# Start-up and pipeline reordering of the blur and binary-convolution kernel: input loads, pad clearing, a split first-group transpose, band loads and step order

A Trainium2 kernel in raw Bass, reviewed for correctness before it was run.

## The reference

~~~python
import numpy as np
import jax
import jax.numpy as jnp
def _softmax(x, axis=-1):
    return jax.nn.softmax(x, axis=axis)
def _gelu(x):
    return jax.nn.gelu(x, approximate=True)
def _silu(x):
    return jax.nn.silu(x)
def _sigmoid(x):
    return jax.nn.sigmoid(x)
def _layernorm(x, axis=-1, eps=1e-05):
    m = jnp.mean(x, axis=axis, keepdims=True)
    v = jnp.var(x, axis=axis, keepdims=True)
    return (x - m) / jnp.sqrt(v + eps)
def _scatter_add(tgt, idx, src, axis=0):
    return tgt.at[idx].add(src)
def _segment_sum(src, seg, n):
    return jax.ops.segment_sum(src, seg, n)
kernel_name = 'mk_conv_seq_d2_conv_nchw64_r4_80fe60'
def setup_inputs(seed: int=0):
    np.random.seed(seed)
    _w = jnp.asarray
    def _rec_inputs():
        import jax
        import jax.numpy as jnp
        _gk = jax.random.key(seed)
        x = 1.508e-05 + 1 * jax.random.normal(jax.random.fold_in(_gk, 1), (16, 16, 64, 64), jnp.float32)
        return x
    x = _rec_inputs()
    def _L0_conv_setup():
        import jax, jax.numpy as jnp
        import numpy as np
        from jax import lax
        D = 2
        SIGMA = 2.0
        K = 9
        CH = 16
        PAD = (K - 1) // 2
        STRIDE = 1
        def make_gaussian_filter(sigma, k, channels):
            mean = (k - 1) / 2.0
            c = jnp.arange(k, dtype=jnp.float32) - mean
            g1 = jnp.exp(-c ** 2 / (2.0 * sigma ** 2))
            f = g1[:, None] * g1[None, :]
            f = f / jnp.sum(f)
            return jnp.broadcast_to(f[None, None], (channels, 1, k, k))
        def _blur(x, filt, groups):
            return lax.conv_general_dilated(x, filt, window_strides=(STRIDE, STRIDE), padding=[(PAD, PAD), (PAD, PAD)], dimension_numbers=('NCHW', 'OIHW', 'NCHW'), feature_group_count=groups)
        key = jax.random.key(seed)
        x = jax.random.normal(key, (16, CH, 64, 64), dtype=jnp.float32)
        filt = make_gaussian_filter(SIGMA, K, CH)
        return {'x': x, 'filt': filt}
    _L0_conv_all = _L0_conv_setup()
    _L0_conv_in = {k: v for k, v in _L0_conv_all.items() if k in ('filt',)}
    del _L0_conv_all
    def _L1_conv_setup():
        import jax, jax.numpy as jnp
        import numpy as np
        OUT_CHN, IN_CHN, K = (16, 16, 3)
        STRIDE, PADDING = (1, 1)
        def binary_activation(x):
            out_forward = jnp.sign(x)
            m1 = (x < -1).astype(jnp.float32)
            m2 = (x < 0).astype(jnp.float32)
            m3 = (x < 1).astype(jnp.float32)
            out1 = -1.0 * m1 + (x * x + 2.0 * x) * (1.0 - m1)
            out2 = out1 * m2 + (-x * x + 2.0 * x) * (1.0 - m2)
            out3 = out2 * m3 + 1.0 * (1.0 - m3)
            return jax.lax.stop_gradient(out_forward) - jax.lax.stop_gradient(out3) + out3
        def binarize_weights(weights):
            w = weights.reshape(OUT_CHN, IN_CHN, K, K)
            scale = jnp.mean(jnp.abs(w), axis=(1, 2, 3), keepdims=True)
            scale = jax.lax.stop_gradient(scale)
            bw_no_grad = scale * jnp.sign(w)
            clipped = jnp.clip(w, -1.0, 1.0)
            return jax.lax.stop_gradient(bw_no_grad) - jax.lax.stop_gradient(clipped) + clipped
        key = jax.random.key(seed)
        kx, kw = jax.random.split(key)
        x = jax.random.normal(kx, (16, 16, 56, 56), dtype=jnp.float32)
        weights = jax.random.uniform(kw, (OUT_CHN * IN_CHN * K * K, 1), dtype=jnp.float32) * 0.001
        return {'x': x, 'weights': weights}
    _L1_conv_all = _L1_conv_setup()
    _L1_conv_in = {k: v for k, v in _L1_conv_all.items() if k in ('weights',)}
    del _L1_conv_all
    return {'x': x, 'L0_conv_filt': _L0_conv_in['filt'], 'L1_conv_weights': _L1_conv_in['weights']}
def reference(x, L0_conv_filt, L1_conv_weights):
    import jax
    import jax.numpy as jnp
    def _L0_conv_ref(x, filt):
        import jax, jax.numpy as jnp
        import numpy as np
        from jax import lax
        D = 2
        SIGMA = 2.0
        K = 9
        CH = 16
        PAD = (K - 1) // 2
        STRIDE = 1
        def make_gaussian_filter(sigma, k, channels):
            mean = (k - 1) / 2.0
            c = jnp.arange(k, dtype=jnp.float32) - mean
            g1 = jnp.exp(-c ** 2 / (2.0 * sigma ** 2))
            f = g1[:, None] * g1[None, :]
            f = f / jnp.sum(f)
            return jnp.broadcast_to(f[None, None], (channels, 1, k, k))
        def _blur(x, filt, groups):
            return lax.conv_general_dilated(x, filt, window_strides=(STRIDE, STRIDE), padding=[(PAD, PAD), (PAD, PAD)], dimension_numbers=('NCHW', 'OIHW', 'NCHW'), feature_group_count=groups)
        y = _blur(x, filt, CH)
        ones = jnp.ones((1, 1) + x.shape[2:], dtype=x.dtype)
        w = _blur(ones, filt[:1], 1)
        return y / w
    def _L1_conv_ref(x, weights):
        import jax, jax.numpy as jnp
        import numpy as np
        OUT_CHN, IN_CHN, K = (16, 16, 3)
        STRIDE, PADDING = (1, 1)
        def binary_activation(x):
            out_forward = jnp.sign(x)
            m1 = (x < -1).astype(jnp.float32)
            m2 = (x < 0).astype(jnp.float32)
            m3 = (x < 1).astype(jnp.float32)
            out1 = -1.0 * m1 + (x * x + 2.0 * x) * (1.0 - m1)
            out2 = out1 * m2 + (-x * x + 2.0 * x) * (1.0 - m2)
            out3 = out2 * m3 + 1.0 * (1.0 - m3)
            return jax.lax.stop_gradient(out_forward) - jax.lax.stop_gradient(out3) + out3
        def binarize_weights(weights):
            w = weights.reshape(OUT_CHN, IN_CHN, K, K)
            scale = jnp.mean(jnp.abs(w), axis=(1, 2, 3), keepdims=True)
            scale = jax.lax.stop_gradient(scale)
            bw_no_grad = scale * jnp.sign(w)
            clipped = jnp.clip(w, -1.0, 1.0)
            return jax.lax.stop_gradient(bw_no_grad) - jax.lax.stop_gradient(clipped) + clipped
        bw = binarize_weights(weights)
        xa = binary_activation(x)
        y = jax.lax.conv_general_dilated(xa, bw, window_strides=(STRIDE, STRIDE), padding=[(PADDING, PADDING), (PADDING, PADDING)], dimension_numbers=('NCHW', 'OIHW', 'NCHW'))
        return y
    def _gn(v, G=32, eps=1e-05):
        B_, C_, H_, W_ = v.shape
        g = v.reshape(B_, G, C_ // G, H_, W_)
        m = jnp.mean(g, axis=(2, 3, 4), keepdims=True)
        s = jnp.var(g, axis=(2, 3, 4), keepdims=True)
        return ((g - m) / jnp.sqrt(s + eps)).reshape(v.shape)
    def _ln_c(v, eps=1e-06):
        m = jnp.mean(v, axis=1, keepdims=True)
        s = jnp.var(v, axis=1, keepdims=True)
        return (v - m) / jnp.sqrt(s + eps)
    def _ln_t(v, eps=1e-05):
        m = jnp.mean(v, axis=-1, keepdims=True)
        s = jnp.var(v, axis=-1, keepdims=True)
        return (v - m) / jnp.sqrt(s + eps)
    def _to_tokens(v):
        B_, C_, H_, W_ = v.shape
        return v.reshape(B_, C_, H_ * W_).transpose(0, 2, 1)
    def _from_tokens(t, like):
        B_, C_, H_, W_ = like.shape
        return t.transpose(0, 2, 1).reshape(B_, C_, H_, W_)
    x = _L0_conv_ref(x, L0_conv_filt)
    x = _L1_conv_ref(x, L1_conv_weights)
    return x
_drawn_inputs = setup_inputs
def setup_inputs(seed=0):
    import zlib
    import numpy as np
    out = dict(_drawn_inputs(seed))
    spreads = {}
    factors = {}
    for name, (base, spread) in spreads.items():
        noise = np.random.default_rng([zlib.crc32(name.encode()), seed]).standard_normal(out[name].shape)
        drawn = base * np.exp(spread * noise) if base else spread * noise
        out[name] = jnp.asarray(drawn.astype(out[name].dtype))
    for name, factor in factors.items():
        out[name] = (out[name] * factor).astype(out[name].dtype)
    return out
~~~

## The kernel before

This version passed the check below.

~~~python
import concourse.bass as bass
from concourse import mybir
from contextlib import ExitStack
def blur_binary_conv(nc, x, filt, weights, out):
    f32, i32, f8 = mybir.dt.float32, mybir.dt.int32, mybir.dt.float8e4
    ALU, ACT, AX = mybir.AluOpType, mybir.ActivationFunctionType, mybir.AxisListType
    B, C, H, W = x.shape
    K1 = filt.shape[2]
    K2 = 3
    CO = out.shape[1]
    PAD1 = K1 // 2
    S = 8
    NT = H // S
    NI = NT + 1
    SR, RQ = 2, 4
    GROUPS = C // 4
    PAIRS = C // 2
    HALVES = 2
    TH = NT // HALVES
    N = TH * NT * B
    STEPS = HALVES * GROUPS
    ROWS1 = 2 * S + S - 1
    ROW0 = S - 1
    PITCH = ROWS1 * S * 2
    TABLE = S * PITCH
    SLOTS = S + 2
    RUN = N // 4
    SLOT = 2 * S * RUN
    PAIR = SLOTS * SLOT
    R2, Q2 = 4, 2
    WINDOWS = 4
    GB = 4
    KINDS = 3
    MAIN, FROM_ABOVE, FROM_BELOW = range(KINDS)
    WLEN = KINDS * WINDOWS * 128
    RING, Y_RING = 4, 3
    SHARE = 5
    WARM_UP = 34
    COQ = 4
    table = nc.dram_tensor("filter_table", (C * TABLE,), f32)
    sign_words = nc.dram_tensor("sign_words", (HALVES * PAIRS * PAIR,), f32)
    weight_words = nc.dram_tensor("weight_words", (C * R2 * Q2 * WLEN // 4,), f32)
    ctx = ExitStack()
    with ctx:
        def sb(name, shape, dt):
            return ctx.enter_context(nc.sbuf_tensor(name, shape, dt))
        def sem(name):
            return ctx.enter_context(nc.semaphore(name))
        filt_sb = sb("filt_sb", [C, K1, K1], f32)
        table_sb = sb("table_sb", [C, S, ROWS1, S, 2], f32)
        w_in = sb("w_in", [C, CO, K2, K2], f32)
        w_out = sb("w_out", [128, C * K2 * K2], f32)
        w_abs = sb("w_abs", [128, C * K2 * K2], f32)
        w_sum = sb("w_sum", [128, 1], f32)
        scale = sb("scale", [128, 1], f32)
        w_rows = sb("w_rows", [C, R2, Q2, KINDS, WINDOWS, 128], f8)
        w_band = sb("w_band", [128, KINDS, WINDOWS, 128], f8)
        zeros = sb("zeros", [HALVES * PAIRS, SLOT], f32)
        x_raw = sb("x_raw", [128, GROUPS, NI, RQ, W], f32)
        x_edge = sb("x_edge", [128, GROUPS, 2, NI, RQ, S], f32)
        x_t = sb("x_t", [128, GROUPS, NI, NI, 32], f32)
        bands = sb("bands", [128, 2 * GROUPS, 2, 64, 2], f32)
        idle = sb("idle", [128, N], mybir.dt.bfloat16)
        ones_raw = sb("ones_raw", [128, 2, RQ, S], f32)
        ones_cols = sb("ones_cols", [128, 2, 32], f32)
        ones_t = sb("ones_t", [128, NI, NI], f32)
        flip_cols = sb("flip_cols", [128, NT * NT], i32)
        flip = sb("flip", [128, HALVES, TH * NT, B // 4], i32)
        sg = sb("sg", [128, HALVES, PAIRS, N], f8)
        taps = sb("taps", [128, HALVES, GB, 4, N], f8)
        y_cols = sb("y_cols", [128, Y_RING, N], f32)
        y_sb = sb("y_sb", [128, HALVES, CO // COQ, 2, S, W], f32)
        ps_a = [[ctx.enter_context(nc.psum_tensor(f"ps_a{a}{i}", [128, N], f32)) for i in range(2)]
                for a in range(2)]
        ps_b = [ctx.enter_context(nc.psum_tensor(f"ps_b{i}", [128, N], f32)) for i in range(RING)]
        filt_loaded, w_loaded = sem("filt_loaded"), sem("w_loaded")
        table_zeroed, table_filled, table_stored = sem("table_zeroed"), sem("table_filled"), sem("table_stored")
        pads_zeroed, edges_zeroed, edges_ready = sem("pads_zeroed"), sem("edges_zeroed"), sem("edges_ready")
        x_loaded = [sem(f"x_loaded{G}") for G in range(GROUPS)]
        x_loaded_pool = sem("x_loaded_pool")
        bands_loaded = [sem(f"bands_loaded{G}") for G in range(GROUPS)]
        tiles_ready = sem("tiles_ready")
        ones_set, ones_cut, ones_turned, ones_filled, ones_ready = (
            sem("ones_set"), sem("ones_cut"), sem("ones_turned"), sem("ones_filled"), sem("ones_ready"))
        idle_zeroed = sem("idle_zeroed")
        norm_done, flip_cols_ready, flip_ready = sem("norm_done"), sem("flip_cols_ready"), sem("flip_ready")
        abs_ready, sum_ready, scale_ready = sem("abs_ready"), sem("sum_ready"), sem("scale_ready")
        w_rows_zeroed, w_signs_placed, w_rows_ready = (
            sem("w_rows_zeroed"), sem("w_signs_placed"), sem("w_rows_ready"))
        w_rows_stored, w_band_loaded = sem("w_rows_stored"), sem("w_band_loaded")
        zeros_ready, slots_zeroed = sem("zeros_ready"), sem("slots_zeroed")
        sums_done, signs_taken, signs_ready = sem("sums_done"), sem("signs_taken"), sem("signs_ready")
        signs_stored = [sem(f"signs_stored{s}") for s in range(STEPS)]
        taps_loaded = [sem(f"taps_loaded{h}") for h in range(HALVES)]
        y_summed, y_scaled, y_turned = sem("y_summed"), sem("y_scaled"), sem("y_turned")
        sp_stored, act_stored, pool_stored = sem("sp_stored"), sem("act_stored"), sem("pool_stored")
        block = ctx.enter_context(nc.Block())
        def group(h, g):
            return [(h, g, j) for j in range(2)]
        SEAM = group(0, 0) + group(0, 1) + group(0, 2)
        LATE = group(0, 3) + [b for g in range(GB) for b in group(1, g)]
        BANKS = SEAM + LATE
        ORDER = [(0, 0), (1, 0), (0, 1), (1, 1), (0, 2), (0, 3), (1, 2), (1, 3)]
        def step(h, G):
            return ORDER.index((h, G))
        def load_x(eng, G, a, sr, u):
            p = 64 * a + 32 * sr
            first = 1 if sr == 0 else 0
            eng.dma_start(x_raw[p + u:p + 32:2, G, first:first + NT].rearrange("i t r w -> i t (r w)"),
                          bass.AP(x.tensor, ((4 * G + 2 * a + u) * H + RQ * (1 - sr)) * W,
                                  [[C * H * W, B], [S * W, NT], [1, RQ * W]])
                          ).then_inc(x_loaded_pool if (G, a) == (0, 1) else x_loaded[G], 16)
        def wait_x(eng, G):
            if G == 0:
                eng.wait_ge(x_loaded[0], 16 * 4)
                eng.wait_ge(x_loaded_pool, 16 * 4)
            else:
                eng.wait_ge(x_loaded[G], 16 * 8)
        def filter_column(k, d):
            o = 2 * (k % 4) + k // 4
            q, x0, x1 = (slice(0, o + 1), S - o, K1) if d else (slice(o, S), 0, S - o)
            return (table_sb[:, q, ROW0:ROW0 + K1, k, d], filt_sb[:, :, x0:x1].rearrange("c y x -> c x y"))
        def load_bands(eng, G):
            for u in range(2):
                for a in range(2):
                    eng.dma_start(bands[64 * a:64 * a + 64, 2 * G + u].rearrange("k r m d -> k (r m d)"),
                                  bass.AP(table, (4 * G + 2 * a + u) * TABLE,
                                          [[2 * S, S], [PITCH, S], [1, 256]])).then_inc(bands_loaded[G], 16)
        def store_signs(eng, h, G, a):
            for u in range(2):
                eng.dma_start(bass.AP(sign_words, (h * PAIRS + 2 * G + a) * PAIR + SLOT + u * S * RUN,
                                      [[SLOT, S], [RUN, S], [1, RUN]]),
                              sg[64 * u:64 * u + 64, h, 2 * G + a].bitcast(f32)
                              ).then_inc(signs_stored[step(h, G)], 16)
        def load_taps(eng, h, G):
            eng.wait_ge(signs_stored[step(h, G)], 16 * 4)
            for a in range(2):
                p = 16 * (2 * G + a)
                eng.dma_start(taps[p:p + 16, h].rearrange("k g j n -> k g (j n)").bitcast(f32),
                              bass.AP(sign_words, (h * PAIRS + 2 * G + a) * PAIR,
                                      [[4 * RUN, 16], [2 * SLOT, GB], [1, 4 * RUN]])
                              ).then_inc(taps_loaded[h], 16)
        STAGES = [(h, gp) for h in range(HALVES) for gp in range(2)]
        QUARTERS = [(q, tb) for q in range(COQ) for tb in range(2)]
        def store_stage(eng, h, gp, share, done):
            last = max(BANKS.index(b) for b in group(h, 2 * gp) + group(h, 2 * gp + 1))
            eng.wait_ge(y_turned, 2 * (last + 1))
            for q, tb in share:
                for tq in range(2):
                    t = TH * h + 2 * tb + tq
                    eng.dma_start(
                        bass.AP(out.tensor, (q * (CO // COQ) * H + t * S + 4 * gp) * W,
                                [[CO * H * W, B], [H * W, CO // COQ], [1, 4 * W]]),
                        y_sb[32 * q + tb:32 * q + 32:2, h, :, tq, 4 * gp:4 * gp + 4].rearrange(
                            "i c r w -> i c (r w)")).then_inc(done, 16)
        @block.sync
        def _(sp):
            sp.dma_start(filt_sb[:, :, :], filt.rearrange("c a h w -> (c a) h w")).then_inc(filt_loaded, 16)
            for G in range(GROUPS):
                for a in range(2):
                    for sr in range(2):
                        for u in range(2):
                            if (G, a) not in ((0, 1), (2, 1)):
                                load_x(sp, G, a, sr, u)
            for s, (h, G) in enumerate(ORDER):
                sp.wait_ge(signs_ready, s + 1)
                store_signs(sp, h, G, 0)
                if s == 0:
                    sp.wait_ge(slots_zeroed, 32)
                elif s < STEPS - 1:
                    load_taps(sp, *ORDER[s - 1])
            load_taps(sp, *ORDER[-1])
            for h, gp in STAGES[:-1]:
                store_stage(sp, h, gp, QUARTERS[:4], sp_stored)
            store_stage(sp, *STAGES[-1], QUARTERS[:3], sp_stored)
            sp.wait_ge(sp_stored, 16 * (3 * 8 + 6))
        @block.gpsimd
        def _(pool):
            nc.gpsimd.memset(table_sb[:, S // 2:], 0.0).then_inc(table_zeroed, 1)
            for sr in range(2):
                for u in range(2):
                    load_x(pool, 0, 1, sr, u)
            nc.gpsimd.memset(x_edge[:, :, :, :, :, :].rearrange("p g e t r q -> p (g e t r q)"), 0.0
                             ).then_inc(edges_zeroed, 1)
            pool.dma_start(w_in[:, :, :, :].rearrange("c o y x -> c o (y x)"),
                           bass.AP(weights.tensor, 0, [[K2 * K2, C], [C * K2 * K2, CO], [1, K2 * K2]])
                           ).then_inc(w_loaded, 16)
            pool.dma_start(w_out[:, :],
                           bass.AP(weights.tensor, 0, [[C * K2 * K2, CO], [0, 128 // CO], [1, C * K2 * K2]])
                           ).then_inc(w_loaded, 16)
            def edges(G):
                wait_x(pool, G)
                pool.wait_ge(pads_zeroed, 4 if G == 0 else 8)
                if G == 0:
                    pool.wait_ge(edges_zeroed, 1)
                nc.gpsimd.tensor_copy(x_edge[:, G, 0, :, :, PAD1:].rearrange("p t r q -> p (t r) q"),
                                      x_raw[:, G, :, :, 0:PAD1].rearrange("p t r q -> p (t r) q")
                                      ).then_inc(edges_ready, 1)
                nc.gpsimd.tensor_copy(x_edge[:, G, 1, :, :, 0:PAD1].rearrange("p t r q -> p (t r) q"),
                                      x_raw[:, G, :, :, W - PAD1:].rearrange("p t r q -> p (t r) q")
                                      ).then_inc(edges_ready, 1)
            edges(0)
            nc.gpsimd.memset(zeros[:, :], 0.0).then_inc(zeros_ready, 1)
            nc.gpsimd.memset(w_rows[:, :, :, :, :, :].rearrange("c r q k w m -> c (r q k w m)").bitcast(f32), 0.0
                             ).then_inc(w_rows_zeroed, 1)
            edges(1)
            pool.wait_ge(table_stored, 16)
            load_bands(pool, 2)
            load_bands(pool, 3)
            pool.wait_ge(zeros_ready, 1)
            for slot in (0, SLOTS - 1):
                pool.dma_start(bass.AP(sign_words, slot * SLOT, [[PAIR, HALVES * PAIRS], [1, SLOT]]),
                               zeros[:, :]).then_inc(slots_zeroed, 16)
            edges(2)
            edges(3)
            pool.wait_ge(w_signs_placed, 16)
            for kind, to, of in ((FROM_ABOVE, 1, 3), (FROM_BELOW, 2, 0)):
                nc.gpsimd.tensor_copy(w_rows[:, to, :, kind].rearrange("c q w m -> c q (w m)"),
                                      w_rows[:, of, :, MAIN].rearrange("c q w m -> c q (w m)")
                                      ).then_inc(w_rows_ready, 1)
            pool.wait_ge(w_rows_ready, 2)
            for u in range(2):
                pool.dma_start(bass.AP(weight_words, u * Q2 * WLEN // 4,
                                       [[R2 * 2 * Q2 * WLEN // 4, PAIRS], [2 * Q2 * WLEN // 4, R2],
                                        [1, Q2 * WLEN // 4]]),
                               w_rows[u::2].rearrange("c r q k w m -> c r (q k w m)").bitcast(f32)
                               ).then_inc(w_rows_stored, 16)
            pool.wait_ge(w_rows_stored, 32)
            pool.dma_start(w_band[:, :, :, :].rearrange("p k w m -> p (k w m)").bitcast(f32),
                           bass.AP(weight_words, 0, [[WLEN // 4, 128], [1, WLEN // 4]])
                           ).then_inc(w_band_loaded, 16)
            for h, gp in STAGES[:-1]:
                store_stage(pool, h, gp, QUARTERS[4:], pool_stored)
            store_stage(pool, *STAGES[-1], QUARTERS[3:6], pool_stored)
            pool.wait_ge(pool_stored, 16 * (3 * 8 + 6))
        @block.vector
        def _(dve):
            nc.vector.memset(idle[:, :].bitcast(f32), 0.0).then_inc(idle_zeroed, 1)
            nc.vector.memset(table_sb[:, 0:S // 2], 0.0).then_inc(table_zeroed, 1)
            dve.wait_ge(table_zeroed, 2)
            dve.wait_ge(filt_loaded, 16)
            for k in range(SHARE):
                for d in range(2):
                    nc.vector.tensor_copy(*filter_column(k, d)).then_inc(table_filled, 1)
            def clear_pads(groups):
                for a in range(2):
                    p = 64 * a
                    nc.vector.memset(x_raw[p:p + 32, groups, 0].rearrange("p g r w -> p g (r w)"), 0.0
                                     ).then_inc(pads_zeroed, 1)
                    nc.vector.memset(x_raw[p + 32:p + 64, groups, NT].rearrange("p g r w -> p g (r w)"), 0.0
                                     ).then_inc(pads_zeroed, 1)
            def turn(G):
                wait_x(dve, G)
                dve.wait_ge(pads_zeroed, 4 if G == 0 else 8)
                nc.vector.transpose(x_t[:, G, 1:NT],
                                    x_raw[:, G, :, :, PAD1:W - PAD1].rearrange("p t r (j q) -> p j (t r) q", q=S)
                                    ).then_inc(tiles_ready, 1)
                dve.wait_ge(edges_ready, 2 * G + 2)
                for e in range(2):
                    nc.vector.transpose(x_t[:, G, e * NT], x_edge[:, G, e].rearrange("p t r q -> p t (r q)")
                                        ).then_inc(tiles_ready, 1)
            def ones():
                nc.vector.memset(ones_raw[:, :, :, :], 1.0).then_inc(ones_set, 1)
                dve.wait_ge(ones_set, 1)
                nc.vector.memset(ones_raw[:, 0, :, 0:PAD1], 0.0).then_inc(ones_cut, 1)
                nc.vector.memset(ones_raw[:, 1, :, PAD1:], 0.0).then_inc(ones_cut, 1)
                dve.wait_ge(ones_cut, 2)
                nc.vector.transpose(ones_cols[:, :, :], ones_raw[:, :, :, :].rearrange("p e r q -> p e (r q)")
                                    ).then_inc(ones_turned, 1)
                nc.vector.memset(ones_t[:, :, :], 1.0).then_inc(ones_turned, 1)
                dve.wait_ge(ones_turned, 2)
                for e in range(2):
                    nc.vector.tensor_copy(ones_t[:, e * NT], ones_cols[:, e, 0:NI]).then_inc(ones_filled, 1)
                dve.wait_ge(ones_filled, 2)
                nc.vector.memset(ones_t[0:32, :, 0], 0.0).then_inc(ones_ready, 1)
                nc.vector.memset(ones_t[32:64, :, NT], 0.0).then_inc(ones_ready, 1)
            def flips():
                dve.wait_ge(norm_done, 1)
                nc.vector.tensor_scalar(flip_cols[:, :], ps_b[0][:, 0:NT * NT], 0.0, -2139062144.0,
                                        ALU.is_lt, ALU.mult).then_inc(flip_cols_ready, 1)
                dve.wait_ge(flip_cols_ready, 1)
                nc.vector.tensor_copy(flip[:, :, :, :].rearrange("p h t w -> p (h t) w"),
                                      flip_cols[:, :, None].to_broadcast([128, NT * NT, B // 4])
                                      ).then_inc(flip_ready, 1)
                dve.wait_ge(flip_ready, 1)
            def weight_scales():
                dve.wait_ge(w_loaded, 32)
                nc.vector.scalar_tensor_tensor(out=w_abs[:, :], in0=w_out[:, :], scalar=-1.0,
                                               in1=w_out[:, :], op0=ALU.mult, op1=ALU.max
                                               ).then_inc(abs_ready, 1)
                dve.wait_ge(abs_ready, 1)
                nc.vector.reduce_sum(w_sum[:, :], w_abs[:, :], axis=AX.X).then_inc(sum_ready, 1)
                dve.wait_ge(sum_ready, 1)
                nc.vector.tensor_scalar(scale[:, :], w_sum[:, :], 1.0 / (C * K2 * K2), None, ALU.mult
                                        ).then_inc(scale_ready, 1)
            def divide(s):
                h, G = ORDER[s]
                dve.wait_ge(signs_taken, 2 * s + 2)
                pair = sg[:, h, 2 * G:2 * G + 2].bitcast(i32)
                nc.vector.tensor_tensor(
                    pair, pair,
                    flip[:, h].rearrange("p t w -> p (t w)")[:, None, :].to_broadcast([128, 2, N // 4]),
                    ALU.bitwise_xor).then_inc(signs_ready, 1)
            def turn_back(b, h, g, j):
                dve.wait_ge(y_scaled, b + 1)
                for tq in range(2):
                    nc.vector.transpose(
                        y_sb[:, h, :, tq, 2 * g:2 * g + 2].rearrange("p c r (t j k) -> p t c r j k", j=2, k=4)[
                            :, :, :, :, j],
                        y_cols[:, b % Y_RING].rearrange("p (b q t i) -> p q t i b", b=2, q=2, t=NT)[:, tq]
                    ).then_inc(y_turned, 1)
            clear_pads(slice(0, 1))
            turn(0)
            ones()
            clear_pads(slice(1, GROUPS))
            flips()
            turn(1)
            divide(0)
            divide(1)
            turn(2)
            divide(2)
            turn(3)
            weight_scales()
            for s in range(3, STEPS):
                divide(s)
            for b, bank in enumerate(BANKS):
                turn_back(b, *bank)
        @block.scalar
        def _(act_e):
            act_e.wait_ge(table_zeroed, 2)
            act_e.wait_ge(filt_loaded, 16)
            for k in range(SHARE, S):
                for d in range(2):
                    to, of = filter_column(k, d)
                    nc.scalar.activation(to, of, ACT.Copy).then_inc(table_filled, 1)
            act_e.wait_ge(table_filled, 2 * S)
            act_e.dma_start(bass.AP(table, 0, [[TABLE, C], [1, TABLE]]),
                            table_sb[:, :, :, :, :].rearrange("c q r k d -> c (q r k d)")).then_inc(table_stored, 16)
            act_e.wait_ge(table_stored, 16)
            load_bands(act_e, 0)
            load_bands(act_e, 1)
            for sr in range(2):
                for u in range(2):
                    load_x(act_e, 2, 1, sr, u)
            def place_weight_signs():
                act_e.wait_ge(w_loaded, 32)
                act_e.wait_ge(w_rows_zeroed, 1)
                for rho in range(2):
                    for kappa in range(4):
                        for first in range(2):
                            s = first + kappa + 1
                            taps_x = slice(0, K2, 2) if first == 0 else slice(1, 2)
                            nw = 2 - first
                            rows = w_rows[:, :, s % 2, MAIN, s // 2:s // 2 + nw, 4 * rho + kappa::8]
                            r0 = R2 - 1 - rho
                            nc.scalar.activation(
                                rows[:, r0 - K2 + 1:r0 + 1].rearrange("c r w o -> c w r o"),
                                w_in[:, :, ::-1, taps_x].rearrange("c o y x -> c x y o"),
                                ACT.Sign, saturate=False).then_inc(w_signs_placed, 1)
            def take_signs(s):
                h, G = ORDER[s]
                for a in range(2):
                    act_e.wait_ge(sums_done, 2 * s + a + 1)
                    nc.scalar.activation(sg[:, h, 2 * G + a], ps_a[a][s % 2][:, :], ACT.Sign, saturate=False
                                         ).then_inc(signs_taken, 1)
            def send_signs(s):
                act_e.wait_ge(signs_ready, s + 1)
                store_signs(act_e, *ORDER[s], 1)
            def scale_sums(b):
                act_e.wait_ge(y_summed, b + 1)
                if b >= Y_RING:
                    act_e.wait_ge(y_turned, 2 * (b - Y_RING + 1))
                nc.scalar.activation(y_cols[:, b % Y_RING], ps_b[b % RING][:, :], ACT.Copy, scale=scale[:, 0:1]
                                     ).then_inc(y_scaled, 1)
            take_signs(0)
            take_signs(1)
            send_signs(0)
            place_weight_signs()
            for s in range(2, STEPS):
                take_signs(s)
                if s == 2:
                    send_signs(1)
                send_signs(s)
            load_taps(act_e, *ORDER[-2])
            act_e.wait_ge(scale_ready, 1)
            for b in range(len(BANKS)):
                scale_sums(b)
            store_stage(act_e, *STAGES[-1], QUARTERS[6:], act_stored)
            act_e.wait_ge(act_stored, 16 * 4)
        @block.tensor
        def _(pe):
            def blur(s):
                h, G = ORDER[s]
                if h == 0:
                    pe.wait_ge(bands_loaded[G], 16 * 4)
                    pe.wait_ge(tiles_ready, 3 * G + 3)
                if s >= 2:
                    pe.wait_ge(signs_taken, 2 * (s - 2) + 2)
                shifts = [(dr, dc) for dr in range(2) for dc in range(2)]
                for i, (dr, dc) in enumerate(shifts):
                    for a in range(2):
                        rows = slice(64 * a, 64 * a + 64)
                        for u in range(2):
                            last = nc.tensor.matmul(
                                ps_a[a][s % 2][64 * u:64 * u + 64, :],
                                bands[rows, 2 * G + u, dr, :, dc],
                                x_t[rows, G, dc:dc + NT, TH * h + dr:TH * h + dr + TH, u::2].rearrange(
                                    "p j t i -> p t j i"),
                                start=(i == 0), stop=(i == len(shifts) - 1))
                        if i == len(shifts) - 1:
                            last.then_inc(sums_done, 1)
            def norm():
                pe.wait_ge(ones_ready, 2)
                for i, (dr, dc) in enumerate([(dr, dc) for dr in range(2) for dc in range(2)]):
                    for u in range(2):
                        last = nc.tensor.matmul(
                            ps_b[0][64 * u:64 * u + 64, 0:NT * NT], bands[0:64, 0, dr, :, dc],
                            ones_t[0:64, dc:dc + NT, dr:dr + NT].rearrange("p j t -> p t j"),
                            start=(i == 0), stop=(i == 3))
                last.then_inc(norm_done, 1)
            def window(j, w):
                col = 2 * j - 1 + w
                if col < 0:
                    return col % 4, slice(1, NT), slice(0, NT - 1)
                if col > 3:
                    return col % 4, slice(0, NT - 1), slice(1, NT)
                return col, slice(0, NT), slice(0, NT)
            def bank_sums(b, h, g, j):
                if b >= RING:
                    pe.wait_ge(y_scaled, b - RING + 1)
                elif b == 0:
                    pe.wait_ge(flip_ready, 1)
                bank = ps_b[b % RING][:, :].rearrange("m (t j i) -> m t j i", t=TH, j=NT)
                more = []
                if g == 0:
                    more.append((FROM_ABOVE, h, GB - 1, slice(1, TH), slice(0, TH - 1)))
                    if h == 1:
                        more.append((FROM_ABOVE, 0, GB - 1, slice(0, 1), slice(TH - 1, TH)))
                if g == GB - 1:
                    more.append((FROM_BELOW, h, 0, slice(0, TH - 1), slice(1, TH)))
                    if h == 0:
                        more.append((FROM_BELOW, 1, 0, slice(TH - 1, TH), slice(0, 1)))
                order = (1, 2, 0, 3)
                for w in order:
                    col, o, r = window(j, w)
                    last = nc.tensor.matmul(
                        bank[:, :, o], w_band[:, MAIN, w],
                        taps[:, h, GB - 1 - g, col].rearrange("k (t j i) -> k t j i", t=TH, j=NT)[:, :, r],
                        start=(w == order[0]), stop=(w == order[-1] and not more), skip_group_check=True)
                for kind, h2, g2, to, of in more:
                    for w in order:
                        col, o, r = window(j, w)
                        last = nc.tensor.matmul(
                            bank[:, to, o], w_band[:, kind, w],
                            taps[:, h2, GB - 1 - g2, col].rearrange("k (t j i) -> k t j i", t=TH, j=NT)[:, of, r],
                            start=False, stop=(w == order[-1] and to == more[-1][3]), skip_group_check=True)
                last.then_inc(y_summed, 1)
            def warm_up():
                pe.wait_ge(idle_zeroed, 1)
                for _ in range(WARM_UP):
                    nc.tensor.matmul(ps_b[RING - 1][:, :], idle[:, 0:128], idle[:, :], start=True, stop=True)
            warm_up()
            blur(0)
            norm()
            for s in range(1, STEPS):
                blur(s)
            pe.wait_ge(w_band_loaded, 16)
            pe.wait_ge(taps_loaded[0], 16 * PAIRS)
            for b, bank in enumerate(SEAM):
                bank_sums(b, *bank)
            pe.wait_ge(taps_loaded[1], 16 * PAIRS)
            for b, bank in enumerate(LATE):
                bank_sums(len(SEAM) + b, *bank)
_INS = ["x", "L0_conv_filt", "L1_conv_weights"]
def kernel(**inputs):
    import numpy as _np
    import concourse.bacc as _bacc
    from concourse import mybir as _mybir
    from concourse.bass_utils import run_bass_kernel_spmd as _run
    nc = _bacc.Bacc("TRN2", target_bir_lowering=False, num_devices=1)
    arrays, args = {}, []
    for name in _INS:
        a = _np.ascontiguousarray(inputs[name])
        arrays[f"in_{name}_dram"] = a
        args.append(nc.dram_tensor(f"in_{name}_dram", a.shape, _mybir.dt.from_np(a.dtype), kind="ExternalInput").ap())
    dt = _mybir.dt.from_np(_np.dtype("float32"))
    args.append(nc.dram_tensor("out_0_dram", inputs["x"].shape, dt, kind="ExternalOutput").ap())
    blur_binary_conv(nc, *args)
    r = _run(nc, [arrays], core_ids=[0])
    return r.results[0]["out_0_dram"]
~~~

## The change

The change shortens the start of the kernel and rebalances its engines. All group-0 image loads move to the sync queue, pad clearing moves from the vector engine to GpSimd, and the first group's transposes are split so that the upper half can be blurred before the lower half is turned. Band loads for group 0 are shared between the sync and scalar queues, and a dummy Sign activation brings in the scalar engine's table early. The step order is rearranged so that group 2's upper half is blurred before group 1's lower half.

~~~diff
--- before.py
+++ after.py
@@ -33,9 +33,9 @@
     KINDS = 3
     MAIN, FROM_ABOVE, FROM_BELOW = range(KINDS)
     WLEN = KINDS * WINDOWS * 128
     RING, Y_RING = 4, 3
-    SHARE = 5
+    SHARE = 4
     WARM_UP = 34
     COQ = 4
     table = nc.dram_tensor("filter_table", (C * TABLE,), f32)
     sign_words = nc.dram_tensor("sign_words", (HALVES * PAIRS * PAIR,), f32)
@@ -59,8 +59,9 @@
         x_raw = sb("x_raw", [128, GROUPS, NI, RQ, W], f32)
         x_edge = sb("x_edge", [128, GROUPS, 2, NI, RQ, S], f32)
         x_t = sb("x_t", [128, GROUPS, NI, NI, 32], f32)
         bands = sb("bands", [128, 2 * GROUPS, 2, 64, 2], f32)
+        idle_sign = sb("idle_sign", [C, 1], f32)
         idle = sb("idle", [128, N], mybir.dt.bfloat16)
         ones_raw = sb("ones_raw", [128, 2, RQ, S], f32)
         ones_cols = sb("ones_cols", [128, 2, 32], f32)
         ones_t = sb("ones_t", [128, NI, NI], f32)
@@ -76,14 +77,13 @@
         filt_loaded, w_loaded = sem("filt_loaded"), sem("w_loaded")
         table_zeroed, table_filled, table_stored = sem("table_zeroed"), sem("table_filled"), sem("table_stored")
         pads_zeroed, edges_zeroed, edges_ready = sem("pads_zeroed"), sem("edges_zeroed"), sem("edges_ready")
         x_loaded = [sem(f"x_loaded{G}") for G in range(GROUPS)]
-        x_loaded_pool = sem("x_loaded_pool")
         bands_loaded = [sem(f"bands_loaded{G}") for G in range(GROUPS)]
         tiles_ready = sem("tiles_ready")
         ones_set, ones_cut, ones_turned, ones_filled, ones_ready = (
             sem("ones_set"), sem("ones_cut"), sem("ones_turned"), sem("ones_filled"), sem("ones_ready"))
-        idle_zeroed = sem("idle_zeroed")
+        idle_zeroed, sign_table_loaded = sem("idle_zeroed"), sem("sign_table_loaded")
         norm_done, flip_cols_ready, flip_ready = sem("norm_done"), sem("flip_cols_ready"), sem("flip_ready")
         abs_ready, sum_ready, scale_ready = sem("abs_ready"), sem("sum_ready"), sem("scale_ready")
         w_rows_zeroed, w_signs_placed, w_rows_ready = (
             sem("w_rows_zeroed"), sem("w_signs_placed"), sem("w_rows_ready"))
@@ -99,31 +99,25 @@
             return [(h, g, j) for j in range(2)]
         SEAM = group(0, 0) + group(0, 1) + group(0, 2)
         LATE = group(0, 3) + [b for g in range(GB) for b in group(1, g)]
         BANKS = SEAM + LATE
-        ORDER = [(0, 0), (1, 0), (0, 1), (1, 1), (0, 2), (0, 3), (1, 2), (1, 3)]
+        ORDER = [(0, 0), (1, 0), (0, 1), (0, 2), (1, 1), (0, 3), (1, 2), (1, 3)]
         def step(h, G):
             return ORDER.index((h, G))
         def load_x(eng, G, a, sr, u):
             p = 64 * a + 32 * sr
             first = 1 if sr == 0 else 0
             eng.dma_start(x_raw[p + u:p + 32:2, G, first:first + NT].rearrange("i t r w -> i t (r w)"),
                           bass.AP(x.tensor, ((4 * G + 2 * a + u) * H + RQ * (1 - sr)) * W,
                                   [[C * H * W, B], [S * W, NT], [1, RQ * W]])
-                          ).then_inc(x_loaded_pool if (G, a) == (0, 1) else x_loaded[G], 16)
-        def wait_x(eng, G):
-            if G == 0:
-                eng.wait_ge(x_loaded[0], 16 * 4)
-                eng.wait_ge(x_loaded_pool, 16 * 4)
-            else:
-                eng.wait_ge(x_loaded[G], 16 * 8)
+                          ).then_inc(x_loaded[G], 16)
         def filter_column(k, d):
             o = 2 * (k % 4) + k // 4
             q, x0, x1 = (slice(0, o + 1), S - o, K1) if d else (slice(o, S), 0, S - o)
             return (table_sb[:, q, ROW0:ROW0 + K1, k, d], filt_sb[:, :, x0:x1].rearrange("c y x -> c x y"))
-        def load_bands(eng, G):
+        def load_bands(eng, G, halves=range(2)):
             for u in range(2):
-                for a in range(2):
+                for a in halves:
                     eng.dma_start(bands[64 * a:64 * a + 64, 2 * G + u].rearrange("k r m d -> k (r m d)"),
                                   bass.AP(table, (4 * G + 2 * a + u) * TABLE,
                                           [[2 * S, S], [PITCH, S], [1, 256]])).then_inc(bands_loaded[G], 16)
         def store_signs(eng, h, G, a):
@@ -156,12 +150,15 @@
         @block.sync
         def _(sp):
             sp.dma_start(filt_sb[:, :, :], filt.rearrange("c a h w -> (c a) h w")).then_inc(filt_loaded, 16)
             for G in range(GROUPS):
+                if G == 1:
+                    sp.wait_ge(table_stored, 16)
+                    load_bands(sp, 0, (0,))
                 for a in range(2):
                     for sr in range(2):
                         for u in range(2):
-                            if (G, a) not in ((0, 1), (2, 1)):
+                            if (G, a) != (2, 1):
                                 load_x(sp, G, a, sr, u)
             for s, (h, G) in enumerate(ORDER):
                 sp.wait_ge(signs_ready, s + 1)
                 store_signs(sp, h, G, 0)
@@ -176,22 +173,20 @@
             sp.wait_ge(sp_stored, 16 * (3 * 8 + 6))
         @block.gpsimd
         def _(pool):
             nc.gpsimd.memset(table_sb[:, S // 2:], 0.0).then_inc(table_zeroed, 1)
-            for sr in range(2):
-                for u in range(2):
-                    load_x(pool, 0, 1, sr, u)
             nc.gpsimd.memset(x_edge[:, :, :, :, :, :].rearrange("p g e t r q -> p (g e t r q)"), 0.0
                              ).then_inc(edges_zeroed, 1)
-            pool.dma_start(w_in[:, :, :, :].rearrange("c o y x -> c o (y x)"),
-                           bass.AP(weights.tensor, 0, [[K2 * K2, C], [C * K2 * K2, CO], [1, K2 * K2]])
-                           ).then_inc(w_loaded, 16)
-            pool.dma_start(w_out[:, :],
-                           bass.AP(weights.tensor, 0, [[C * K2 * K2, CO], [0, 128 // CO], [1, C * K2 * K2]])
-                           ).then_inc(w_loaded, 16)
+            pool.wait_ge(edges_zeroed, 1)
+            for a in range(2):
+                p = 64 * a
+                nc.gpsimd.memset(x_raw[p:p + 32, :, 0].rearrange("p g r w -> p g (r w)"), 0.0
+                                 ).then_inc(pads_zeroed, 1)
+                nc.gpsimd.memset(x_raw[p + 32:p + 64, :, NT].rearrange("p g r w -> p g (r w)"), 0.0
+                                 ).then_inc(pads_zeroed, 1)
             def edges(G):
-                wait_x(pool, G)
-                pool.wait_ge(pads_zeroed, 4 if G == 0 else 8)
+                pool.wait_ge(x_loaded[G], 16 * 8)
+                pool.wait_ge(pads_zeroed, 4)
                 if G == 0:
                     pool.wait_ge(edges_zeroed, 1)
                 nc.gpsimd.tensor_copy(x_edge[:, G, 0, :, :, PAD1:].rearrange("p t r q -> p (t r) q"),
                                       x_raw[:, G, :, :, 0:PAD1].rearrange("p t r q -> p (t r) q")
@@ -199,14 +194,20 @@
                 nc.gpsimd.tensor_copy(x_edge[:, G, 1, :, :, 0:PAD1].rearrange("p t r q -> p (t r) q"),
                                       x_raw[:, G, :, :, W - PAD1:].rearrange("p t r q -> p (t r) q")
                                       ).then_inc(edges_ready, 1)
             edges(0)
+            pool.dma_start(w_in[:, :, :, :].rearrange("c o y x -> c o (y x)"),
+                           bass.AP(weights.tensor, 0, [[K2 * K2, C], [C * K2 * K2, CO], [1, K2 * K2]])
+                           ).then_inc(w_loaded, 16)
+            pool.dma_start(w_out[:, :],
+                           bass.AP(weights.tensor, 0, [[C * K2 * K2, CO], [0, 128 // CO], [1, C * K2 * K2]])
+                           ).then_inc(w_loaded, 16)
+            pool.wait_ge(table_stored, 16)
+            load_bands(pool, 2)
             nc.gpsimd.memset(zeros[:, :], 0.0).then_inc(zeros_ready, 1)
+            edges(1)
             nc.gpsimd.memset(w_rows[:, :, :, :, :, :].rearrange("c r q k w m -> c (r q k w m)").bitcast(f32), 0.0
                              ).then_inc(w_rows_zeroed, 1)
-            edges(1)
-            pool.wait_ge(table_stored, 16)
-            load_bands(pool, 2)
             load_bands(pool, 3)
             pool.wait_ge(zeros_ready, 1)
             for slot in (0, SLOTS - 1):
                 pool.dma_start(bass.AP(sign_words, slot * SLOT, [[PAIR, HALVES * PAIRS], [1, SLOT]]),
@@ -241,24 +242,18 @@
             dve.wait_ge(filt_loaded, 16)
             for k in range(SHARE):
                 for d in range(2):
                     nc.vector.tensor_copy(*filter_column(k, d)).then_inc(table_filled, 1)
-            def clear_pads(groups):
-                for a in range(2):
-                    p = 64 * a
-                    nc.vector.memset(x_raw[p:p + 32, groups, 0].rearrange("p g r w -> p g (r w)"), 0.0
-                                     ).then_inc(pads_zeroed, 1)
-                    nc.vector.memset(x_raw[p + 32:p + 64, groups, NT].rearrange("p g r w -> p g (r w)"), 0.0
-                                     ).then_inc(pads_zeroed, 1)
-            def turn(G):
-                wait_x(dve, G)
-                dve.wait_ge(pads_zeroed, 4 if G == 0 else 8)
-                nc.vector.transpose(x_t[:, G, 1:NT],
-                                    x_raw[:, G, :, :, PAD1:W - PAD1].rearrange("p t r (j q) -> p j (t r) q", q=S)
+            def turn(G, rows=slice(0, NI)):
+                dve.wait_ge(x_loaded[G], 16 * 8)
+                dve.wait_ge(pads_zeroed, 4)
+                nc.vector.transpose(x_t[:, G, 1:NT, rows],
+                                    x_raw[:, G, rows, :, PAD1:W - PAD1].rearrange("p t r (j q) -> p j (t r) q", q=S)
                                     ).then_inc(tiles_ready, 1)
                 dve.wait_ge(edges_ready, 2 * G + 2)
                 for e in range(2):
-                    nc.vector.transpose(x_t[:, G, e * NT], x_edge[:, G, e].rearrange("p t r q -> p t (r q)")
+                    nc.vector.transpose(x_t[:, G, e * NT, rows],
+                                        x_edge[:, G, e, rows].rearrange("p t r q -> p t (r q)")
                                         ).then_inc(tiles_ready, 1)
             def ones():
                 nc.vector.memset(ones_raw[:, :, :, :], 1.0).then_inc(ones_set, 1)
                 dve.wait_ge(ones_set, 1)
@@ -308,26 +303,28 @@
                         y_sb[:, h, :, tq, 2 * g:2 * g + 2].rearrange("p c r (t j k) -> p t c r j k", j=2, k=4)[
                             :, :, :, :, j],
                         y_cols[:, b % Y_RING].rearrange("p (b q t i) -> p q t i b", b=2, q=2, t=NT)[:, tq]
                     ).then_inc(y_turned, 1)
-            clear_pads(slice(0, 1))
-            turn(0)
             ones()
-            clear_pads(slice(1, GROUPS))
+            turn(0, slice(0, TH + 1))
+            turn(0, slice(TH + 1, NI))
             flips()
             turn(1)
             divide(0)
+            turn(2)
             divide(1)
-            turn(2)
             divide(2)
             turn(3)
+            divide(3)
             weight_scales()
-            for s in range(3, STEPS):
+            for s in range(4, STEPS):
                 divide(s)
             for b, bank in enumerate(BANKS):
                 turn_back(b, *bank)
         @block.scalar
         def _(act_e):
+            act_e.wait_ge(idle_zeroed, 1)
+            nc.scalar.activation(idle_sign[:, :], idle[0:C, 0:1], ACT.Sign).then_inc(sign_table_loaded, 1)
             act_e.wait_ge(table_zeroed, 2)
             act_e.wait_ge(filt_loaded, 16)
             for k in range(SHARE, S):
                 for d in range(2):
@@ -336,9 +333,9 @@
             act_e.wait_ge(table_filled, 2 * S)
             act_e.dma_start(bass.AP(table, 0, [[TABLE, C], [1, TABLE]]),
                             table_sb[:, :, :, :, :].rearrange("c q r k d -> c (q r k d)")).then_inc(table_stored, 16)
             act_e.wait_ge(table_stored, 16)
-            load_bands(act_e, 0)
+            load_bands(act_e, 0, (1,))
             load_bands(act_e, 1)
             for sr in range(2):
                 for u in range(2):
                     load_x(act_e, 2, 1, sr, u)
@@ -392,9 +389,11 @@
             def blur(s):
                 h, G = ORDER[s]
                 if h == 0:
                     pe.wait_ge(bands_loaded[G], 16 * 4)
-                    pe.wait_ge(tiles_ready, 3 * G + 3)
+                    pe.wait_ge(tiles_ready, 3 * G + 6 if G else 3)
+                elif G == 0:
+                    pe.wait_ge(tiles_ready, 6)
                 if s >= 2:
                     pe.wait_ge(signs_taken, 2 * (s - 2) + 2)
                 shifts = [(dr, dc) for dr in range(2) for dc in range(2)]
                 for i, (dr, dc) in enumerate(shifts):
~~~

## The check

The check is the build for the chip, then a run in the instruction-level simulator with its race detector on. The run must end, and the outputs must be finite and agree with the reference within bounds. The ways it can end:

A. it passes
B. a data race: two accesses to the same memory (SBUF, PSUM or DRAM) that nothing orders, a PSUM bank conflict among them
C. a semaphore race: a wait that different increments can meet, or an increment or clear that is not ordered with a wait and can change what the wait sees
D. deadlock or hang: instructions wait on each other for ever, whether the build finds the cycle, the simulator stops, or the run times out
E. NaN or inf turns up in an output or on the way
F. wrong values: finite, but they differ from the reference by more than the check allows
G. a read of memory that was never written or still holds another tile's data, or an access out of bounds
H. the build refuses the kernel: no space, an operand or instruction that the hardware rules do not allow, or a check of the builder such as low-precision accumulation
I. the chip stops the program with an error

## The review, before the run

**Split transpose of group 0 (least trusted place).** `turn(0, slice(0, TH + 1))` writes `x_t` rows 0–4 for all nine `j`. `turn(0, slice(TH + 1, NI))` writes rows 5–8.
- `blur(0)` is (0,0) and reads `TH * h + dr : TH * h + dr + TH`, which is rows 0–4 at most. It waits for `tiles_ready` 3, the three transposes of the first call.
- `blur(1)` is (1,0) and reads rows 4–8. It waits for 6 through the new `elif G == 0`.
- While PE reads rows 0–4, the vector engine writes rows 5–8. The bytes are disjoint but interleaved through the `j` stride. The earlier passing version already had unordered interleaved writes to `table_sb` from two engines, so such strided accesses are told apart.
- Later groups give 9, 12 and 15, which match `3 * G + 6`. The (1,G) steps for G≥1 need no wait, because (0,G) precedes each of them in `ORDER`.

**Transpose shapes.** The inputs are [7,20,8] and [7,16,8], against outputs [7,5,32] and [7,4,32]. Each 32-element block is still one (j,t). Merging `(t r)` stays legal because t steps 256 and r steps 64. Non-contiguous outputs with four free dimensions were already used in `turn_back`.

**Pads.** Four GpSimd memsets cover every group and count `pads_zeroed` to 4. Both `edges` and `turn` wait for 4. The image DMAs write rows 1–8 (`sr` 0) or 0–7 (`sr` 1), so they never touch pad row 0 or 8. Each memset covers 32 partitions starting at 0, 32, 64 or 96.

**x_loaded.** Each group has eight loads of 16 and a wait of `16 * 8`. Only (2,1) is issued by ACT, ahead of `take_signs(0)`. No use of `wait_x`, `x_loaded_pool` or `clear_pads` remains.

**Bands.** Group 0 gets two DMAs from SP (`(0,)`) and two from ACT (`(1,)`), 64 in all, which is the full wait. Every issuer first waits for `table_stored`. That semaphore depends on the filter load, the table memsets and the 16 column copies (8 + 8 with `SHARE = 4`), never on image data. SP's wait before group 1 therefore cannot close a cycle.

**Deadlock trace.**
- DVE runs `ones`, both halves of `turn(0)`, `flips`, `turn(1)`, `divide(0)`, `turn(2)`, `divide(1)`, `divide(2)`, `turn(3)`, `divide(3)`.
- `flips` needs `norm`, which follows `blur(0)`; of the turns, that needs only the first half-turn.
- ACT's `send_signs(0)` needs `divide(0)`, which needs `edges(1)`. Pool reaches `edges(1)` after `table_stored`.
- `take_signs(2)` follows `place_weight_signs`, which needs `w_loaded` 32 and `w_rows_zeroed`. Pool supplies both without waiting for ACT beyond the table store.
- `divide(3)` needs `take_signs(3)`, behind `send_signs(1)` and `send_signs(2)`. Those need only `divide(1)` and `divide(2)`, both issued earlier. `blur(3)` is (0,2) and needs tiles 12 and bands 2, both available by then.
- Pool's wait for 16 `w_signs_placed` comes after `edges(3)`, so it blocks no turn.

**ORDER and taps.** SP loads taps for steps 0–5 and 7, and ACT loads step 6, (1,2). Each half receives eight loads, matching `16 * PAIRS`. `signs_stored` is indexed by `step`, so it follows the new order. `ps_a` reuse is still guarded by `signs_taken` two steps back.

**Dummy Sign.** `idle` is zeroed before the read (`act_e.wait_ge(idle_zeroed, 1)`). PE only reads it. `idle_sign` has no reader and `sign_table_loaded` no waiter, so neither can mislead a wait. It adds four bytes per partition to about 198 KB, under the roughly 208 KiB the Trainium skill's SBUF page calls usable.

**PSUM.** `norm` in `ps_b[0]` is read after `norm_done`, and bank 0 is reused after `flip_ready`. This is unchanged.

**Numerics.** Column k=4 is now copied by ACT in fp32, as columns 5–7 already were. Matmul order within each bank is unchanged.

Chances: A 93, B 2, C 1, D 1, E 0.5, F 1, G 0.5, H 1, I 0.

Forecast: A

## The result

The version passed the check. It also gave the right result on a Trainium2 chip.

## Which parts matter

Each of these was run through the same check:

- the change without its part at lines 330 to 396 (from `act_e.wait_ge(table_zeroed, 2)`) of the kernel before: failed with a data race ("RaceCondition: Single-core race (core 0) / WRITE(bands) without proper synchronization with prior op WRITE(bands) that updates bands_loaded0 to 16, but this WRITE only waited on bands_loaded0 >= 0. Both are SDMA packets (numbered per (queue, engine) ring, over the whole run, in the order their producers registered them): prior is packets on HWDGE queue of SP (qSPDynamicHW) engines 0,1,2,3,4,5,6,7 (#9 on engine 0); current is packets on HWDGE queue of Activation (qActDynamicHW) engines 0,1,2,3,4,5,6,7 (#1 on engine 0): different DMA queues, and nothing bu")

## Why

**Group 0's bands, now loaded from two queues.** This is the place the left-out run tested. SP issues `load_bands(sp, 0, (0,))` and ACT issues `load_bands(act_e, 0, (1,))`. The two calls write `bands[64 * a:64 * a + 64, 2 * G + u]` for different `a`, so SP fills partitions 0–63 and ACT fills 64–127. Each issues two DMAs, one per `u`. Together they raise `bands_loaded[0]` to 64, which is the `16 * 4` that `blur` waits for.

Leaving out the change at lines 330 to 396 restores `load_bands(act_e, 0)` while SP's new loads stay. Both queues then write the a = 0 half. The detector reported `WRITE(bands) without proper synchronization with prior op WRITE(bands)`, the prior op on the SP queue and the current one on the Activation queue, which had `only waited on bands_loaded0 >= 0`. Both queues wait for `table_stored`, but that does not order either write against the other. That version would also issue six DMAs against a wait sized for four, so 64 could be reached before all six had landed; the reported failure is the write race, not this.

**The split transpose.** `turn(0, slice(0, TH + 1))` writes rows 0–4 and counts `tiles_ready` to 3. Step 0 reads rows 0–4, because `TH * h + dr` starts at 0 or 1 and spans 4 rows. `turn(0, slice(TH + 1, NI))` writes rows 5–8 and counts to 6. Step 1 is (1, 0); it reads rows 4–8 and waits for 6 by the new `elif G == 0:`. PE may read rows 0–4 while DVE writes rows 5–8, but those bytes are disjoint.

Groups 1 to 3 then finish at 9, 12 and 15, matching `3 * G + 6 if G else 3`. The old `3 * G + 3` would let group 1's blur start at 6, before any of its transposes. The left-out part contained this wait too, but the reported failure is the one on `bands`. The old wait on its own is not run.

**Pads.** The four GpSimd memsets cover all groups and raise `pads_zeroed` to 4. Both `edges` and `turn` wait for 4. The image loads write rows 1–8 for `sr` 0 and rows 0–7 for `sr` 1, so they miss the pad rows. Keeping the old count of 8 would have made later groups wait for ever; not run.

**Progress with SP's new wait.** `sp.wait_ge(table_stored, 16)` now stands before the loads of groups 1 to 3. The store depends on the filter load, which SP issued first, on the `idle` memset that ACT now waits for, on the two table memsets and on the 16 column copies. With `SHARE = 4`, DVE and ACT make eight copies each. None of these needs image data, so no cycle closes.

**The new step order.** Step 3 is now (0, 2) and needs `tiles_ready` 12. DVE has `turn(2)` before `divide(1)`, so the tiles are issued before `divide(3)` waits for that step's signs. `signs_stored` is indexed through `step(h, G)`, and each half still receives eight tap loads against `16 * PAIRS`.

**What stays unsettled.** No run isolates the PE waits, the pad move, the step order or the dummy Sign. Their safety rests on the waits and counts in the code, on the passing run and on the chip run. No timing is shown, so whether the change is faster is open.

## On a chip

The result states that this version also gave the right result on a Trainium2 chip, so the usual gap after a simulator pass is closed for that run. How it behaves under other chip timings rests on the waits in the code; nothing shown measures it.

## The review in hindsight

The forecast of A was right. The step that bears most on the evidence is the band count: "Group 0 gets two DMAs from SP (`(0,)`) and two from ACT (`(1,)`), 64 in all, which is the full wait." The left-out run failed at exactly this place, once ACT's call no longer named only its half.

That paragraph checked the count and the `table_stored` wait, but did not say that the two queues write disjoint partition halves. The disjointness is what keeps the writes from racing, and `bands[64 * a:64 * a + 64, ...]` shows it directly.

The review gave its least trust to the split transpose. Its row and count arithmetic there (rows 0–4 at 3, rows 4–8 at 6, later groups at 9, 12 and 15) matches the code, and the run bears it out. Its precedent for interleaved strided writes, the `table_sb` column copies shared by DVE and ACT, is also sound.

## What to carry to other kernels

When one load is split between two issuing queues, change both call sites together, and check that the destinations are disjoint as well as that the increments add up to the wait. A common earlier wait does not order the two writes against each other, and the Trainium skill's page on DMA bandwidth and descriptors says that the ordering a kernel author has between two DMAs is to wait for the first one's full completion count before issuing the second; placing both on one queue is no substitute. When a producer is split into more pieces, recompute every later threshold on its semaphore.
